# A change to a kernel

A Trainium2 kernel in raw Bass. Each change is traced through the code before it is run; then its result is given, and at the end why.

## The inputs

From the reference program:

~~~python
kernel_name = 'mk_decoder_postln_d1_seqx_r8_d62d4e'
~~~

The reference program's inputs, by name, type and shape:

~~~text
x: float32 [64, 128, 128]
ctx_768: float32 [64, 77, 96]
L0_attn_attention_mask: float32 [4, 128]
L0_attn_rel_embeddings: float32 [64, 128]
L0_attn_Wq: float32 [128, 128]
L0_attn_bq: float32 [128]
L0_attn_Wk: float32 [128, 128]
L0_attn_bk: float32 [128]
L0_attn_Wv: float32 [128, 128]
L0_attn_bv: float32 [128]
L0_attn_Wo: float32 [128, 128]
L0_attn_bo: float32 [128]
L0_attn_ln_scale: float32 [128]
L0_attn_ln_bias: float32 [128]
L0_xattn_W_d2v: float32 [128, 96]
L0_xattn_b_d2v: float32 [128]
L0_xattn_W_img: float32 [128, 128]
L0_xattn_b_img: float32 [128]
L0_xattn_W_txt: float32 [128, 128]
L0_xattn_b_txt: float32 [128]
L0_xattn_W_att0: float32 [64, 128]
L0_xattn_b_att0: float32 [64]
L0_xattn_W_att1: float32 [64, 128]
L0_xattn_b_att1: float32 [64]
L0_xattn_W_f1: float32 [512, 256]
L0_xattn_b_f1: float32 [512]
L0_xattn_W_f2: float32 [128, 512]
L0_xattn_b_f2: float32 [128]
L0_ffn_Wg: float32 [4, 128, 4]
L0_ffn_bg: float32 [4, 4]
L0_ffn_W1: float32 [4, 128, 512]
L0_ffn_b1: float32 [4, 512]
L0_ffn_W2: float32 [4, 512, 128]
L0_ffn_b2: float32 [4, 128]
~~~

## The kernel

This version passes the check below. Parts that the changes do not touch are left out, as marked.

~~~python
import math
from contextlib import ExitStack
import numpy as np
import concourse.bass as bass
from concourse import mybir
F32 = mybir.dt.float32
F16 = mybir.dt.float16
BF16 = mybir.dt.bfloat16
ALU = mybir.AluOpType
ACT = mybir.ActivationFunctionType
AX_X = mybir.AxisListType.X
AX_XY = mybir.AxisListType.XY
RMAX = bass.bass_isa.ReduceOp.max
P = 128
B, S, H = 64, 128, 128
NB = 4
NBLK = B // NB
TOK = NB * S
# ... lines 19 to 23 left out
HG = 4
UNITS = NB * NH // HG
# ... lines 26 to 46 left out
class Count:
    def __init__(self, sem, per, credit=0):
        self.sem, self.per, self.credit = sem, per, credit
    def at(self, i, n):
        return i * self.per + (n + self.credit)
# ... lines 52 to 62 left out
    out, at = [], 0
# ... lines 64 to 68 left out
        at = end
    return out
def hold(eng, spare, sem, value):
    eng.wait_ge(sem, value)
    eng.sem_inc(spare, 1)
# ... lines 74 to 82 left out
def attention_stage(nc, held, dr, X):
    with ExitStack() as ctx:
        def sb(name, shape, dt=F32):
            return ctx.enter_context(nc.sbuf_tensor("a_" + name, shape, dt))
        def bank(name, dt=F32):
            return ctx.enter_context(nc.psum_tensor("a_" + name, [P, 512], dt))
        def sem(name):
            return held.enter_context(nc.semaphore("a_" + name))
        Wq, Wk, Wv, Wo = (sb(n, [P, H]) for n in ("Wq", "Wk", "Wv", "Wo"))
        bq, bk = sb("bq", [P, 1]), sb("bk", [P, 1])
# ... lines 93 to 95 left out
        half = sb("half", [P, NB])
# ... lines 97 to 102 left out
        QH, QL, KH, KL = (sb(n, [P, TOK], F16) for n in ("QH", "QL", "KH", "KL"))
# ... lines 104 to 108 left out
        POS = sb("POS", [P, 2, ROWX, S])
        VN = sb("VN", [P, NB, NH, DH])
        V = sb("V", [P, NB, NH, DH + 1])
        T = sb("T", [P, 3, HG, S])
# ... lines 113 to 118 left out
        XO, XL, R = (sb(n, [P, NB, H]) for n in ("XO", "XL", "R"))
        st = sb("st", [P, NB, 6])
        mv = sb("mv", [P, NB, 2])
        rstd = sb("rstd", [P, NB])
        flat = POS[:, :, :, :].rearrange("p f x r -> p (f x r)")
# ... lines 124 to 156 left out
        t_ok = Count(sem("t_ok"), UNITS, credit=2)
# ... lines 158 to 166 left out
        x_ok = Count(sem("x_ok"), 2)
        r_ok = Count(sem("r_ok"), 1, credit=1)
        link_s = Count(sem("link"), 7, credit=1)
        var_ok = Count(sem("var_ok"), 2)
        rstd_ok = Count(sem("rstd_ok"), 2)
        spare_pool, spare_dve, spare_sp = sem("spare_pool"), sem("spare_dve"), sem("spare_sp")
        block = ctx.enter_context(nc.Block())
        c2p_col, p2c_col = position_buckets()
        loads = [(dr["rel"], rel), (dr["Wk"], Wk[:, :]), (dr["bk"].rearrange("(p a) -> p a", a=1), bk[:, :])]
# ... lines 176 to 437 left out
        def _(act):
# ... lines 439 to 464 left out
            def exponentials(i, u):
                act.wait_ge(t_ok.sem, t_ok.at(i, u + 1))
                act.wait_ge(et_ps.sem, et_ps.at(i, u - 2))
                for h in range(HG):
                    last = act.activation(E[:, u % 3, h, :], T[:, u % 3, h, :], ACT.Exp, bias=nm[:, u % 3, h:h + 1],
                                          scale=-1.0)
# ... lines 471 to 513 left out
        def _(dve):
# ... lines 515 to 715 left out
                            evacuate(i, 1, c)
                    if u == UNITS + TAIL - 1:
                        output_sum(i)
            body(0, first=True)
            with dve.Fori(1, NBLK - 1) as i:
                body(i)
# ... lines 722 to 727 stand in the diff
MAGIC = 12582912.0
FFN = 512
# ... lines 730 to 736 stand in the diff
            return ctx.enter_context(nc.sbuf_tensor("b_" + name, shape, dt))
        def bank(name, dt=F32):
            return ctx.enter_context(nc.psum_tensor("b_" + name, [P, 2048 // mybir.dt.size(dt)], dt))
        def sem(name):
            used.append(ctx.enter_context(nc.semaphore("b_" + name)))
            return used[-1]
        VIS = sb("VIS", [P, B, CTX])
        IMG = sb("IMG", [P, B, CTX])
        KT = [VIS, sb("KT1", [P, B, CTX])]
        shape = {"d2v": (P, 1, DIN), "img": (P, 1, H), "txt": (P, 1, H), "att0": (H // 2, 1, H),
                 "att1": (H // 2, 1, H), "f1": (P, OC, 2 * H), "f2": (P, 1, FFN)}
        def views(tile, dt):
            flat, at, out = tile[:, :, :].rearrange("p b c -> p (b c)"), 0, {}
            if dt != F32:
                flat = flat.bitcast(dt)
            for n in QUANT:
                m, c, k = shape[n]
                out[n] = flat[0:m, at:at + c * k].rearrange("p (c k) -> p c k", c=c)
# ... lines 755 to 757 left out
        QT = {"d2v": sb("QTd2v", [P, 1, P], BF16), "img": sb("QTimg", [P, 1, P], BF16),
              "txt": sb("QTtxt", [P, 1, P], BF16), "att0": sb("QTatt0", [P, 1, P], BF16),
              "att1": sb("QTatt1", [P, 1, P], BF16), "f1": sb("QTf1", [P, 2, FFN], BF16),
              "f2": sb("QTf2", [P, OC, P], BF16)}
        col = {n: sb("c" + n, [P, 1]) for n in ("d2v", "img", "txt", "att0", "att1")}
        bf1 = sb("bf1", [P, OC])
        att_all = sb("att_all", [P, 2, H // 2])
        bf2_all = sb("bf2_all", [P, H])
        wsum = sb("wsum", [P, 7])
        wscale, whalf, wneg = (sb(n, [P, 7]) for n in ("wscale", "whalf", "wneg"))
        ones = sb("ones", [P, P])
        identb = sb("identb", [P, P], BF16)
        ident = sb("ident", [P, P])
        QN = ("ctx", "vis", "img", "x", "cat", "h")
# ... lines 772 to 778 stand in the diff
        r32 = sb("r32", [P, 4, TOK])
        qb = sb("qb", [P, 4, TOK], BF16)
        qT = sb("qT", [P, 4, TOK], BF16)
        FU = sb("FU", [P, 4, NB, S])
        T = sb("T", [P, 4, NB, CTX])
        A = sb("A", [P, 4, NB, CTX])
        AT = sb("AT", [P, 4, NB, S])
# ... lines 786 to 788 left out
        QF = IMG[:, :, :].rearrange("p b d -> p (b d)").bitcast(BF16)[:, 0:B * S].rearrange("p (b s) -> p b s", b=B)
        HR = KT[0][:, :, :].rearrange("p b d -> p (b d)")[:, 0:2 * OC * TOK].rearrange("p (j c t) -> p j c t", j=2, c=OC)
        QH = KT[1][:, :, :].rearrange("p b d -> p (b d)").bitcast(BF16)[:, 0:2 * OC * TOK]\
            .rearrange("p (j c t) -> p j c t", j=2, c=OC)
        R = AT[:, 0:2, :, :]
        st = sb("st", [P, 2, NB, 6])
        mv = sb("mv", [P, 2, NB, 2])
        rstd = sb("rstd", [P, 2, NB])
        half = sb("half", [P, NB])
        weights, loaded, consts = sem("weights"), sem("loaded"), sem("consts")
        spare_pool, spare_dve, spare_act = sem("spare_pool"), sem("spare_dve"), sem("spare_act")
        bk = [bank(f"b{n}") for n in range(8)]
        loads = []
# ... lines 802 to 816 left out
        with nc.Block() as block:
# ... lines 818 to 821 left out
            def _(sp):
                with nc.allow_non_contiguous_dma(reason="bias columns, once"):
                    for k, (src, dst) in enumerate(loads):
                        sp.dma_start(dst, src).then_inc(weights if k < len(QUANT) else loaded, 16)
            @block.gpsimd
            def _(pool):
                identity(pool, ident[:, :], P, consts, 0)
                pool.memset(ones[:, :], 1.0).then_inc(consts, 1)
                pool.memset(half[:, :], -0.5).then_inc(consts, 1)
                pool.wait_ge(consts, 4)
                pool.tensor_copy(identb[:, :], ident[:, :]).then_inc(consts, 1)
# ... lines 833 to 865 left out
            def _(pe):
                pe.wait_ge(w_sum, 1)
                pe.wait_ge(consts, 5)
                pe.matmul(bk[0][:, 0:7], ones[:, :], wsum[:, :], start=True, stop=True).then_inc(w_tot, 1)
                pe.wait_ge(w_q, 7)
                for t, (name, c, k) in enumerate(tiles):
                    m, n = Wn[name].shape[0], min(P, Wn[name].shape[2] - k * P)
                    if t >= 8:
                        pe.wait_ge(w_cp, t - 7)
                    pe.transpose(bk[t % 8][0:n, 0:m // 2].bitcast(BF16), Wb[name][:, c, k * P:k * P + n],
                                 identb[0:m, 0:m]).then_inc(w_ps, 1)
            @block.scalar
            def _(act):
                for t, (name, c, k) in enumerate(tiles):
                    m, n = Wn[name].shape[0], min(P, Wn[name].shape[2] - k * P)
                    dst = QT[name][0:n, k, c * P:c * P + m]
                    act.wait_ge(w_ps, t + 1)
                    src = bk[t % 8][0:n, 0:m // 2].bitcast(BF16)
                    if m < P:
                        act.activation(QT[name][0:n, 0, m:2 * m], src, ACT.Copy)
                    act.activation(dst, src, ACT.Copy).then_inc(w_cp, 1)
        def amax(block, q, src, w=None, more=()):
            red, tot, chain = sem(f"red{q}"), sem(f"tot{q}"), sem(f"qchain{q}")
            @block.gpsimd
            def _(pool):
                pool.wait_ge(red, 1)
                pool.partition_all_reduce(gm[:, q:q + 1], am[:, q:q + 1], P, RMAX).then_inc(tot, 1)
# ... lines 893 to 911 left out
        def linear_pass(tag, q, src, src_rows, width, transposed, weight, dst):
            r_ok, q_ok, t_ps, t_ok, m_ps = (Count(sem(tag + n), 4) for n in ("r_ok", "q_ok", "t_ps", "t_ok", "m_ps"))
            m_ok = Count(sem(tag + "m_ok"), 4, credit=4)
            cols = NB * width
            with nc.Block() as block:
                @block.vector
                def _(dve):
                    with dve.Fori(0, NBLK // 4) as i:
                        for j in range(4):
                            hold(dve, spare_dve, m_ok.sem, m_ok.at(i, j - 3))
                            dve.tensor_scalar(r32[0:src_rows, j, 0:cols].rearrange("p (b d) -> p b d", b=NB),
                                              src[0:src_rows, bass.ds((i * 4 + j) * NB, NB), :],
                                              qi[0:src_rows, q:q + 1], MAGIC, ALU.mult, ALU.add).then_inc(r_ok.sem, 1)
                        for j in range(4):
                            dve.wait_ge(r_ok.sem, r_ok.at(i, j + 1))
                            dve.tensor_scalar(qb[0:src_rows, j, 0:cols], r32[0:src_rows, j, 0:cols], MAGIC, 127.0,
                                              ALU.subtract, ALU.min).then_inc(q_ok.sem, 1)
# ... lines 929 to 950 left out
                def _(act):
                    jw = QUANT.index(weight)
                    act.sem_inc(m_ok.sem, m_ok.credit)
                    with act.Fori(0, NBLK // 4) as i:
# ... lines 955 to 961 left out
                        for j in range(4):
                            act.wait_ge(m_ps.sem, m_ps.at(i, j + 1))
                            act.activation(dst[:, bass.ds((i * 4 + j) * NB, NB), :],
                                           bk[4 + j][:, 0:CB4].rearrange("p (b c) -> p b c", b=NB),
                                           ACT.Identity, bias=col[weight][:, :],
                                           scale=sc[:, jw:jw + 1]).then_inc(m_ok.sem, 1)
# ... lines 968 to 976 left out
            def _(dve):
                dve.reduce_sum(avg[:, :], IMG[:, :, :], AX_X).then_inc(avg_ok, 1)
                dve.wait_ge(avg_ok, 1)
                dve.tensor_scalar(avg[:, :], avg[:, :], 1.0 / CTX, None, ALU.mult).then_inc(avg_ok, 1)
                dve.wait_ge(avg_ok, 2)
            amax(block, 2, IMG[:, :, :], w=(3, 4))
        r_ok, q_ok, m_ps = (Count(sem("k_" + n), 4) for n in ("r_ok", "q_ok", "m_ps"))
# ... lines 984 to 1006 left out
            def _(pe):
                with pe.Fori(0, NBLK // 4) as i:
                    for j in range(4):
                        pe.wait_ge(q_ok.sem, q_ok.at(i, j + 1))
                        pe.wait_ge(m_ok.sem, m_ok.at(i, j - 1))
                        at = 3 * (j % 2)
                        for l in range(2):
                            pe.matmul(bk[at + l][:, 0:CB4], QT[f"att{l}"][:, 0, :], qb[:, j, 0:CB4], start=True, stop=True)
                        for b in range(NB):
                            for l in range(2):
                                last = pe.matmul(bk[at + 2][0:CTX, b * H + l * H // 2:b * H + (l + 1) * H // 2],
                                                 qb[:, j, b * CTX:(b + 1) * CTX], QT[f"att{l}"][:, 0, 0:H // 2],
                                                 start=True, stop=True)
                        last.then_inc(m_ps.sem, 1)
            @block.scalar
            def _(act):
                act.sem_inc(m_ok.sem, m_ok.credit)
                with act.Fori(0, NBLK // 4) as i:
                    for j in range(4):
                        at = 3 * (j % 2)
                        act.wait_ge(kv_ok.sem, kv_ok.at(i, j - 3))
                        act.wait_ge(m_ps.sem, m_ps.at(i, j + 1))
                        for l in range(2):
                            act.activation(KB[0:CTX, j, l, :, :],
                                           bk[at + 2][0:CTX, :].rearrange("p (b l d) -> p b l d", b=NB, l=2)[:, :, l, :],
                                           ACT.Identity, scale=sc[0:CTX, 3 + l:4 + l])
                        for l in range(2):
                            last = act.activation(KT[l][:, bass.ds((i * 4 + j) * NB, NB), :],
                                                  bk[at + l][:, 0:CB4].rearrange("p (b c) -> p b c", b=NB),
                                                  ACT.Identity, bias=col[f"att{l}"][:, :], scale=sc[:, 3 + l:4 + l])
                        last.then_inc(m_ok.sem, 1)
# ... lines 1038 to 1041 left out
        r_ok, q_ok, t_ps, t_ok, f_ps, f_ok = (Count(sem("t_" + n), 4) for n in
# ... lines 1043 to 1046 left out
        with nc.Block() as block:
            @block.gpsimd
            def _(pool):
                with pool.Fori(0, NBLK // 4) as i:
                    for l in range(2):
                        for j in range(4):
                            if l == 0:
                                hold(pool, spare_pool, q_ok.sem, q_ok.at(i, j + 1))
                            else:
                                hold(pool, spare_pool, v_ps.sem, v_ps.at(i, j + 1))
                            for d in range(2):
                                last = pool.tensor_copy(KK[0:CTX, j, :, d * H // 2:(d + 1) * H // 2],
                                                        KV[l][0:CTX, bass.ds((i * 4 + j) * NB, NB), :])
                            last.then_inc(kk.sem, 1)
            @block.vector
            def _(dve):
                with dve.Fori(0, NBLK // 4) as i:
# ... lines 1064 to 1071 left out
                    for l in range(2):
# ... lines 1073 to 1091 left out
                        for j in range(4):
# ... lines 1093 to 1098 left out
                            dve.scalar_tensor_tensor(dst, bk[j][:, :], 0.1, src,
                                                     ALU.mult, ALU.add).then_inc(u_ok.sem, 1)
            @block.tensor
            def _(pe):
                with pe.Fori(0, NBLK // 4) as i:
                    for j in range(4):
                        pe.wait_ge(q_ok.sem, q_ok.at(i, j + 1))
# ... lines 1106 to 1108 left out
                        last.then_inc(t_ps.sem, 1)
                    for j in range(4):
                        pe.wait_ge(t_ok.sem, t_ok.at(i, j + 1))
# ... lines 1112 to 1139 left out
            def _(act):
                with act.Fori(0, NBLK // 4) as i:
                    for j in range(4):
                        act.wait_ge(t_ps.sem, t_ps.at(i, j + 1))
                        act.activation(qT[:, j, :], bk[j][:, 0:TOK // 2].bitcast(BF16), ACT.Copy).then_inc(t_ok.sem, 1)
                    for j in range(4):
                        act.wait_ge(f_ps.sem, f_ps.at(i, j + 1))
                        act.activation(FU[:, j, :, :].rearrange("p b s -> p (b s)"), bk[4 + j][:, :], ACT.Identity,
                                       bias=col["txt"][:, :], scale=sc[:, 2:3]).then_inc(f_ok.sem, 1)
                    for l in range(2):
                        for j in range(4):
                            n = 4 * l + j + 1
                            act.wait_ge(su_ok.sem, su_ok.at(i, n))
                            act.activation(A[:, j, :, :], T[:, j, :, :], ACT.Exp, scale=EMB_SCALE).then_inc(e_ok.sem, 1)
                        for j in range(4):
                            n = 4 * l + j + 1
# ... lines 1156 to 1162 stand in the diff
        hm_ok = Count(sem("h_max"), 1)
        def hidden(pe, blk, oc, dst):
            pe.matmul(dst, QT["f1"][:, 0, oc * P:(oc + 1) * P], QF[:, bass.ds(blk * NB, NB), :], start=True, stop=False)
            return pe.matmul(dst, QT["f1"][:, 1, oc * P:(oc + 1) * P],
# ... lines 1167 to 1172 stand in the diff
                dve.tensor_scalar(flat, flat, qi[:, 4:5], MAGIC, ALU.mult, ALU.add).then_inc(quant, 1)
                dve.tensor_scalar(qavg32[:, :], avg[:, :], qi[:, 4:5], MAGIC, ALU.mult, ALU.add).then_inc(quant, 1)
                dve.memset(HM[:, :], -3.0e38).then_inc(quant, 1)
                dve.wait_ge(quant, 3)
                dve.tensor_scalar(QF[:, :, :].rearrange("p b s -> p (b s)"), flat, MAGIC, 127.0,
                                  ALU.subtract, ALU.min).then_inc(quant, 1)
                dve.tensor_scalar(qavg[:, :], qavg32[:, :], MAGIC, 127.0, ALU.subtract, ALU.min).then_inc(quant, 1)
                dve.sem_inc(hr_ok.sem, hr_ok.credit)
                with dve.Fori(0, NBLK // 2) as i:
                    for n in range(2 * OC):
                        dve.wait_ge(h_ps.sem, h_ps.at(i, n + 1))
                        dve.reduce_max(hm[:, n:n + 1], bk[n][:, :], AX_X).then_inc(hr_ok.sem, 1)
                    dve.wait_ge(hr_ok.sem, hr_ok.at(i, 2 * OC))
                    dve.tensor_tensor(HM[:, :], HM[:, :], hm[:, :], ALU.max).then_inc(hm_ok.sem, 1)
                    hold(dve, spare_dve, hm_ok.sem, hm_ok.at(i, 1))
            @block.tensor
            def _(pe):
                pe.wait_ge(quant, 5)
                with pe.Fori(0, NBLK // 2) as i:
                    for n in range(2 * OC):
                        hold(pe, spare_act, hr_ok.sem, hr_ok.at(i, n + 1 - 2 * OC))
                        hidden(pe, i * 2 + n // OC, n % OC, bk[n][:, :]).then_inc(h_ps.sem, 1)
        with nc.Block() as block:
            hv = sem("hv")
            @block.scalar
            def _(act):
                for n in range(2 * OC):
                    act.activation(hm[:, n:n + 1], HM[:, n:n + 1], ACT.Relu, bias=bf1[:, n % OC:n % OC + 1],
                                   scale=sc[:, 5:6]).then_inc(hv, 1)
            @block.vector
# ... lines 1203 to 1220 stand in the diff
                    for n in range(2 * OC):
                        hold(pe, spare_act, hr_ok.sem, hr_ok.at(i, 2 * OC * nxt + n + 1 - OC))
                        blk = ((i + 1) & (NBLK // 2 - 1)) * 2 + n // OC if nxt else n // OC
                        hidden(pe, blk, n % OC, bk[n % OC][:, :]).then_inc(h_ps.sem, 1)
                pe.sem_inc(t_ps.sem, t_ps.credit)
                hidden_chunks(0, 0)
                with pe.Fori(0, NBLK // 2) as i:
                    for j in range(2):
                        pe.wait_ge(q_ok.sem, q_ok.at(i, (j + 1) * OC))
                        for t in range(NB):
                            for oc in range(OC):
                                last = pe.matmul(bk[4 + j][:, t * H:(t + 1) * H], QH[:, j, oc, t * S:(t + 1) * S],
                                                 QT["f2"][:, oc, :], start=oc == 0, stop=oc == OC - 1)
                        last.then_inc(y_ps.sem, 1)
                    hidden_chunks(i, 1)
                    for j in range(2):
                        pe.wait_ge(t_ok.sem, t_ok.at(i, j - 1))
                        pe.wait_ge(n_ok.sem, n_ok.at(i, j + 1))
                        for t in range(NB):
                            last = pe.transpose(bk[6 + j][:, t * S:(t + 1) * S], R[:, j, t, :], ident[:, :])
                        last.then_inc(t_ps.sem, 1)
            @block.scalar
            def _(act):
                def relus(i, nxt):
# ... lines 1245 to 1288 stand in the diff
                        hold(dve, spare_dve, st_ok.sem, st_ok.at(i, n))
                        for t in range(NB):
                            last = dve.bn_aggr(mv[:, j, t, :], st[:, j, t, :])
                        last.then_inc(mv_ok.sem, 1)
                        dve.wait_ge(mv_ok.sem, mv_ok.at(i, n))
# ... lines 1294 to 1313 stand in the diff
        def bank(name, dt=F32):
# ... lines 1315 to 1323 stand in the diff
        bg_all = sb("bg_all", [P, ROUNDS, EXPERTS])
        b2 = sb("b2", [P, EXPERTS])
        ident = sb("ident", [P, P])
        below = sb("below", [P, NB, EXPERTS, EXPERTS])
        euler = sb("euler", [P, NB * EXPERTS])
        Ch, Cl = (sb(n, [P, 2, TOK], F16) for n in ("Ch", "Cl"))
# ... lines 1330 to 1336 left out
        CWB = sb("CWB", [P, 2, EXPERTS, TOK])
        HF = sb("HF", [P, 4, TOK])
        Hh, Hl = (sb(n, [P, 2, OC, TOK], F16) for n in ("Hh", "Hl"))
        ACC = sb("ACC", [P, 2, TOK])
        PR = sb("PR", [P, 2, TOK])
        bH = [bank(f"H{n}") for n in range(4)]
        bY = [bank(f"Y{n}") for n in range(2)]
# ... lines 1344 to 1352 stand in the diff
        LOADS = 16 * len(loads)
        with nc.Block() as block:
            @block.sync
            def _(sp):
                with nc.allow_non_contiguous_dma(reason="small weights and biases, once"):
                    for src, dst in loads:
                        sp.dma_start(dst, src).then_inc(loaded, 16)
            @block.gpsimd
            def _(pool):
                identity(pool, ident[:, :], P, consts, 0)
                pool.memset(below[:, :, :, :], 1.0).then_inc(consts, 1)
                pool.memset(euler[:, :], math.e).then_inc(consts, 1)
                pool.wait_ge(consts, 4)
                pool.affine_select(out=below[:, :, :, :], in_=below[:, :, :, :], compare_op=ALU.is_ge, fill=0.0,
                                   base=-1, pattern=[[0, NB], [1, EXPERTS], [-1, EXPERTS]],
                                   channel_multiplier=0).then_inc(consts, 1)
            @block.vector
# ... lines 1370 to 1376 stand in the diff
                        f, h, l = ((t[tuple([slice(None)] * dims)] for t in (full, hi, lo)))
                        f, h, l = (t.rearrange(flat[dims]) for t in (f, h, l))
                        if stage == 0:
                            ins = dve.tensor_scalar(f, f, WSCALE, None, ALU.mult)
                        elif stage == 1:
                            ins = dve.tensor_copy(h, f)
                        else:
                            ins = dve.tensor_tensor(l, f, h, ALU.subtract)
                        ins.then_inc(chain, 1)
                        n += 1
                    if stage == 0:
                        dve.tensor_scalar(b2[:, :], b2[:, :], WSCALE, None, ALU.mult).then_inc(chain, 1)
                        n += 1
                    dve.wait_ge(chain, n)
        def pairs(name, credit=0):
            return Count(sem(name), 2, credit)
        def groups(name, credit=0):
            return Count(sem(name), GROUPS, credit)
        def chunks(name, credit=0):
# ... lines 1396 to 1398 left out
        rows_in, b_in = Count(sem("rows_in"), 32), Count(sem("b_in"), 2 * 16 * EXPERTS)
        y_ps, p_ok, y_ok = groups("y_ps", credit=1), groups("p_ok", credit=2), groups("y_ok", credit=GROUPS)
        h_ps, hf_ok, hh_ok, hl_ok = (chunks(n, c) for n, c in (("h_ps", 0), ("hf_ok", 0), ("hh_ok", 4), ("hl_ok", 4)))
        route = Count(sem("route"), 2 * 10)
        PASSES = ROUNDS * PAIRED
# ... lines 1404 to 1411 left out
        def up(pe, n, g, f):
# ... lines 1413 to 1417 left out
            pe.matmul(dst, W1l[:, e, cols], Ch[:, j, :], start=False, stop=True).then_inc(h_ps.sem, 1)
        def down(pe, n, g, f):
# ... lines 1420 to 1427 left out
            if f == OC - 1:
                last.then_inc(y_ps.sem, 1)
# ... lines 1430 to 1443 left out
        with nc.Block() as block:
# ... lines 1445 to 1461 left out
            def high_half(act, n, m):
                if not isinstance(n, int):
                    act.wait_ge(h_ps.sem, h_ps.at(n, max(OC, 16 * (m - 1))))
                    act.wait_ge(y_ok.sem, y_ok.at(n, 1 - GROUPS))
                act.activation(Ch[:, m % 2, :], CUR[:, tokens(n, m)], ACT.Copy).then_inc(ch_ok.sem, 1)
            def hidden(act, n, g, f):
                k = g * OC + f
                act.wait_ge(h_ps.sem, h_ps.at(n, k + 1))
                act.wait_ge(hl_ok.sem, hl_ok.at(n, k - 3))
                act.activation(HF[:, k % 4, :], bH[k % 4][:, :], ACT.Gelu_apprx_tanh,
                               bias=b1[:, g % EXPERTS, f:f + 1], scale=1.0 / WSCALE).then_inc(hf_ok.sem, 1)
                if g >= 1 and f == 0:
                    act.wait_ge(y_ps.sem, y_ps.at(n, g - 1))
                act.activation(Hh[:, g % 2, f, :], bH[k % 4][:, :], ACT.Gelu_apprx_tanh,
                               bias=b1[:, g % EXPERTS, f:f + 1], scale=1.0 / WSCALE).then_inc(hh_ok.sem, 1)
# ... lines 1477 to 1483 left out
            def _(act):
                act.sem_inc(hh_ok.sem, hh_ok.credit)
                high_half(act, 0, 0)
                for f in range(OC):
                    hidden(act, 0, 0, f)
                gate_rows_copy(act, 0, 0)
                with act.Fori(0, PASSES) as n:
                    for g in range(1, GROUPS + 1):
                        m, stage = 1 + (g - 1) // EXPERTS, (g - 1) % EXPERTS
                        for f in range(OC):
                            if (stage, f) == (0, 0):
                                high_half(act, n, m)
                            if (stage, f) == (2, 2):
                                gate_rows_copy(act, n, m)
                            hidden(act, n, g, f)
            @block.sync
            def _(sp):
                def spread(n, m):
                    hold(sp, spare_sp, ct_ok.sem, ct_ok.at(n, m + 1))
                    if not isinstance(n, int):
                        hold(sp, spare_sp, b_in.sem, b_in.at(n, 16 * EXPERTS * m))
                        hold(sp, spare_sp, p_ok.sem, p_ok.at(n, EXPERTS * (m - 1)))
                    sp.dma_start(rows[m % 2].rearrange("t e p -> (t e) p"), CWR[:, m % 2, :])\
                        .then_inc(rows_in.sem, 16)
                    hold(sp, spare_sp, rows_in.sem, rows_in.at(n, 16 * (m + 1)))
                    for e in range(EXPERTS):
                        sp.dma_start(CWB[:, m % 2, e, :].rearrange("p (t s) -> p t s", t=NB),
                                     rows[m % 2:m % 2 + 1, :, e, :].to_broadcast([P, NB, P])).then_inc(b_in.sem, 16)
                spread(0, 0)
# ... lines 1513 to 1518 stand in the diff
                    pool.wait_ge(d_ok.sem, d_ok.at(n, m + 1))
                    pool.tensor_tensor(EX[:, :, :].rearrange("p t e -> p (t e)"), euler[:, :],
                                       D[:, :, :].rearrange("p t e -> p (t e)"), ALU.pow).then_inc(ex_ok.sem, 1)
                exponentials(0, 0)
                with pool.Fori(0, PASSES) as n:
                    for m in (1, 2):
                        exponentials(n, m)
            @block.vector
            def _(dve):
                dve.sem_inc(hl_ok.sem, hl_ok.credit)
                dve.sem_inc(p_ok.sem, p_ok.credit)
                dve.sem_inc(y_ok.sem, y_ok.credit)
                def col(t):
                    return t.rearrange("p (t a) -> p t a", a=1).to_broadcast([P, NB, EXPERTS])
                def routing(n, m, part):
# ... lines 1534 to 1541 left out
                    if part == 0:
# ... lines 1543 to 1547 left out
                        dve.tensor_tensor(D[:, :, :], LG[:, :, :], col(mxl[:, :]), ALU.subtract).then_inc(d_ok.sem, 1)
# ... lines 1549 to 1559 left out
                    if part == 3:
                        link(dve.reciprocal(ril[:, :], sml[:, :]))
                        dve.wait_ge(ct_ps.sem, ct_ps.at(n, m))
                        dve.tensor_tensor(CWN[:, :, :], CW[:, :, :], col(ril[:, :]), ALU.mult).then_inc(cw_ok.sem, 1)
# ... lines 1564 to 1567 left out
                def hidden_low(n, g, f):
                    k = g * OC + f
                    dve.wait_ge(hh_ok.sem, hh_ok.at(n, k + 1))
                    if g >= 1 and f == 0:
                        dve.wait_ge(y_ps.sem, y_ps.at(n, g - 1))
# ... lines 1573 to 1600 left out
def output_stage(nc, held, X, CUR, out):
    with ExitStack() as ctx:
        def sb(name, shape, dt=F32):
            return ctx.enter_context(nc.sbuf_tensor("d_" + name, shape, dt))
        def sem(name):
            return held.enter_context(nc.semaphore("d_" + name))
        ident = sb("ident", [P, P])
        half = sb("half", [P, NB])
        CB = sb("CB", [P, 2, TOK])
        R = sb("R", [P, 2, NB, H])
        O = sb("O", [P, 2, NB, H])
        st = sb("st", [P, 2, NB, 6])
        mv = sb("mv", [P, 2, NB, 2])
        rstd = sb("rstd", [P, 2, NB])
        bT = [ctx.enter_context(nc.psum_tensor(f"d_T{n}", [P, 512], F32)) for n in range(2)]
        consts, spare_dve, spare_act = sem("consts"), sem("spare_dve"), sem("spare_act")
        cb_ok, t_ps, x_ok, st_ok, mv_ok, var_ok, rstd_ok, n_ok = (
# ... lines 1618 to 1621 left out
        with nc.Block() as block:
            @block.gpsimd
            def _(pool):
                identity(pool, ident[:, :], P, consts, 0)
                pool.memset(half[:, :], -0.5).then_inc(consts, 1)
                pool.wait_ge(consts, 3)
                with pool.Fori(0, PAIRED) as i:
                    for j in range(2):
                        pool.wait_ge(var_ok.sem, var_ok.at(i, j + 1))
                        pool.tensor_tensor(rstd[:, j, :], rstd[:, j, :], half[:, :], ALU.pow).then_inc(rstd_ok.sem, 1)
            @block.scalar
            def _(act):
                with act.Fori(0, PAIRED) as i:
                    for j in range(2):
                        act.wait_ge(t_ps.sem, t_ps.at(i, j - 1))
                        act.activation(CB[:, j, :], CUR[:, bass.ds((i * 2 + j) * TOK, TOK)], ACT.Copy)\
                            .then_inc(cb_ok.sem, 1)
            @block.tensor
            def _(pe):
                pe.wait_ge(consts, 3)
                pe.sem_inc(t_ps.sem, t_ps.credit)
                with pe.Fori(0, PAIRED) as i:
                    for j in range(2):
                        pe.wait_ge(cb_ok.sem, cb_ok.at(i, j + 1))
                        hold(pe, spare_act, x_ok.sem, x_ok.at(i, j - 1))
                        for t in range(NB):
                            last = pe.transpose(bT[j][:, t * S:(t + 1) * S], CB[:, j, t * S:(t + 1) * S], ident[:, :])
                        last.then_inc(t_ps.sem, 1)
            @block.vector
            def _(dve):
                dve.sem_inc(x_ok.sem, x_ok.credit)
                dve.sem_inc(n_ok.sem, n_ok.credit)
                with dve.Fori(0, PAIRED) as i:
                    for j in range(2):
                        n = j + 1
                        dve.wait_ge(t_ps.sem, t_ps.at(i, n))
                        dve.wait_ge(n_ok.sem, n_ok.at(i, j - 1))
                        dve.tensor_tensor(R[:, j, :, :], bT[j][:, :].rearrange("p (b h) -> p b h", b=NB),
                                          X[:, bass.ds((i * 2 + j) * NB, NB), :], ALU.add).then_inc(x_ok.sem, 1)
                        dve.wait_ge(x_ok.sem, x_ok.at(i, n))
                        for t in range(NB):
                            last = dve.bn_stats(st[:, j, t, :], R[:, j, t, :])
                        last.then_inc(st_ok.sem, 1)
                        hold(dve, spare_dve, st_ok.sem, st_ok.at(i, n))
                        for t in range(NB):
                            last = dve.bn_aggr(mv[:, j, t, :], st[:, j, t, :])
                        last.then_inc(mv_ok.sem, 1)
                        dve.wait_ge(mv_ok.sem, mv_ok.at(i, n))
                        dve.tensor_scalar(rstd[:, j, :], mv[:, j, :, 1], 1e-5, None, ALU.add).then_inc(var_ok.sem, 1)
                    for j in range(2):
                        dve.wait_ge(rstd_ok.sem, rstd_ok.at(i, j + 1))
                        dve.wait_ge(stored[j].sem, stored[j].at(i, 0))
                        for t in range(NB):
                            last = dve.tensor_scalar(O[:, j, t, :], R[:, j, t, :], mv[:, j, t, 0:1],
                                                     rstd[:, j, t:t + 1], ALU.subtract, ALU.mult)
                        last.then_inc(n_ok.sem, 1)
            @block.sync
            def _(sp):
                for j in range(2):
                    sp.sem_inc(stored[j].sem, stored[j].credit)
                with sp.Fori(0, PAIRED) as i:
                    for j in range(2):
                        sp.wait_ge(n_ok.sem, n_ok.at(i, j + 1))
                        sp.dma_start(out_rows[:, bass.ds((i * 2 + j) * NB, NB), :], O[:, j, :, :])\
                            .then_inc(stored[j].sem, 16)
                for j in range(2):
                    sp.wait_ge(stored[j].sem, 16 * (PAIRED + 1))
def build(nc, a, out):
    dr = dict(a)
    for group in ("L0_attn_", "L0_xattn_", "L0_ffn_"):
        dr.update({k[len(group):]: v for k, v in a.items() if k.startswith(group)})
    dr["rel"] = dr["rel_embeddings"]
    with ExitStack() as ctx:
# ... lines 1695 to 1702 stand in the diff
    import concourse.bacc as _bacc
    from concourse import mybir as _mybir
    from concourse.bass_utils import run_bass_kernel_spmd as _run
    nc = _bacc.Bacc("TRN2", target_bir_lowering=False, num_devices=1)
    arrays, aps = {}, {}
    for name, value in inputs.items():
# ... lines 1709 to 1712 left out
    out = nc.dram_tensor("out", (B, S, H), _mybir.dt.float32, kind="ExternalOutput").ap()
# ... lines 1714 to 1716 left out
~~~

## The check

Each version is built for the chip and then run in the instruction-level simulator with its race detector on. The run must end, and the outputs must be finite and agree with the reference within bounds. A version can fail by a data race, a semaphore race, a deadlock, NaN or inf, wrong values, a read of memory that it has not written, or a refusal by the build. The simulator fills memory that was never written with NaN and refuses most reads of bytes that still belong to an earlier tile. The race detector takes semaphore waits and drains, with what follows from them, as order. Queue order serves between TensorE's matmuls and transposes, except in the row-tile case below; on another engine it does not order a compute instruction's write after an earlier compute instruction's read, whatever the distance. It also counts as data races, when nothing orders them, two engines on one PSUM bank and 32-partition quadrant, reads included; two matmuls from different row tiles of one tiling mode into one bank and quadrant; and two Pool instructions in which different Q7 cores both read or both write the same 16 partitions, the cores being counted from each operand's start partition. A wait on an engine's compute instruction covers its earlier compute instructions. Most reads of SBUF or PSUM bytes last written under another tensor's name are refused, padding included.

## Change 1, to the kernel above

~~~diff
--- before.py
+++ after.py
@@ -722,6 +722,16 @@
             body(NBLK - 1, last=True)
             for k in range(len(NORM_STEPS)):
                 norm_step(NBLK - 1, k)
+ROUNDS, EXPERTS = 4, 4
+WSCALE = 256.0
+def expert_weights(SH):
+    n = EXPERTS * FFN
+    flat = SH[:, :]
+    half = flat[:, 2 * n:4 * n].bitcast(F16)
+    full = [flat[:, 0:n], flat[:, n:2 * n]]
+    high = [half[:, 0:n], half[:, n:2 * n]]
+    low = [half[:, 2 * n:3 * n], half[:, 3 * n:4 * n]]
+    return full, high, low
 CTX, DIN = 77, 96
 CB4 = NB * CTX
 PITCH = 80
@@ -730,7 +740,7 @@
 OC = FFN // P
 EMB_SCALE = 1.0 / math.sqrt(H)
 QUANT = ("d2v", "img", "txt", "att0", "att1", "f1", "f2")
-def cross_attention_stage(nc, held, dr, X, CUR):
+def cross_attention_stage(nc, held, dr, X, CUR, SH):
     used = []
     with ExitStack() as ctx:
         def sb(name, shape, dt=F32):
@@ -772,7 +782,7 @@
         am, gm, qs, qi = (sb(n, [P, 6]) for n in ("am", "gm", "qs", "qi"))
         sc = sb("sc", [P, 7])
         C = CUR[:, 0:B * DIN].rearrange("p (b d) -> p b d", b=B)
-        KV = [sb(f"KV{l}", [P, B, H // 2]) for l in range(2)]
+        KV = [SH[:, l * B * H // 2:(l + 1) * B * H // 2].rearrange("p (b d) -> p b d", b=B) for l in range(2)]
         avg = sb("avg", [P, B])
         qavg = sb("qavg", [P, B], BF16)
         qavg32 = sb("qavg32", [P, B])
@@ -1156,7 +1166,15 @@
                             act.wait_ge(at_ps.sem, at_ps.at(i, n))
                             act.activation(AT[0:CTX, j, :, :].rearrange("p b s -> p (b s)"), bk[4 + j][0:CTX, :],
                                            ACT.Copy).then_inc(at_ok.sem, 1)
+        fetched, parts = sem("fetched"), sem("parts")
+        full, high, low = expert_weights(SH)
         with nc.Block() as block:
+            @block.sync
+            def _(sp):
+                sp.dma_start(full[0].rearrange("p (e f) -> p e f", e=EXPERTS), dr["W1"].rearrange("e h f -> h e f"))\
+                    .then_inc(fetched, 16)
+                sp.dma_start(full[1].rearrange("p (e c h) -> p e c h", e=EXPERTS, c=OC),
+                             dr["W2"].rearrange("e (c p) h -> p e c h", p=P)).then_inc(fetched, 16)
             amax(block, 4, FUALL[:, :].rearrange("p (b s) -> p b s", b=B), w=(5,), more=(avg[:, :],))
         quant = sem("quant")
         h_ps, hr_ok = Count(sem("h_ps"), 2 * OC), Count(sem("h_red"), 2 * OC, credit=2 * OC)
@@ -1167,6 +1185,18 @@
                              qavg[:, bass.ds(blk * NB, NB)].rearrange("p (b a) -> p b a", a=1)
                              .to_broadcast([P, NB, S]), start=False, stop=True)
         with nc.Block() as block:
+            @block.gpsimd
+            def _(pool):
+                pool.wait_ge(fetched, 32)
+                for w in full:
+                    pool.tensor_scalar(w, w, WSCALE, 1.0, ALU.mult, ALU.mult).then_inc(parts, 1)
+                pool.wait_ge(parts, 2)
+                for w, hi in zip(full, high):
+                    pool.tensor_copy(hi, w).then_inc(parts, 1)
+                pool.wait_ge(parts, 4)
+                for w, hi, lo in zip(full, high, low):
+                    pool.tensor_tensor(lo, w, hi, ALU.subtract).then_inc(parts, 1)
+                pool.wait_ge(parts, 6)
             @block.vector
             def _(dve):
                 flat = FUALL[:, :]
@@ -1203,18 +1233,30 @@
             def _(dve):
                 dve.wait_ge(hv, 2 * OC)
             amax(block, 5, hm[:, :].rearrange("p (a c) -> p a c", a=1), w=(6,))
-        h_ps, hr_ok, r_ok, q_ok = (Count(sem("y_" + n), 2 * OC, credit=c) for n, c in
-                                   (("h_ps", 0), ("hr_ok", OC), ("r_ok", 0), ("q_ok", 0)))
-        y_ps, s_ok, x_ok, st_ok, mv_ok, var_ok, rstd_ok, n_ok = (
-            Count(sem("y_" + n), 2) for n in ("y_ps", "s_ok", "x_ok", "st_ok", "mv_ok", "var_ok", "rstd_ok", "n_ok"))
-        t_ps, t_ok, xw_ok = (Count(sem("y_" + n), 2, credit=2) for n in ("t_ps", "t_ok", "xw_ok"))
+        h_ps, hr_ok, q_ok = (Count(sem("y_" + n), 2 * OC, credit=c) for n, c in
+                             (("h_ps", 0), ("hr_ok", OC), ("q_ok", 0)))
+        y_ps, st_ok, mv_ok, var_ok, rstd_ok, nb_ok, n_ok, xf_ok = (
+            Count(sem("y_" + n), 2) for n in ("y_ps", "st_ok", "mv_ok", "var_ok", "rstd_ok", "nb_ok", "n_ok", "xf_ok"))
+        t_ps, t_ok, xw_ok, s_ok = (Count(sem("y_" + n), 2, credit=2) for n in ("t_ps", "t_ok", "xw_ok", "s_ok"))
+        folded = sem("y_folded")
+        XF = T[:, :, :, :].rearrange("p j b c -> p (j b c)")[:, 0:2 * TOK].rearrange("p (j b h) -> p j b h", j=2, b=NB)
+        nb = sb("nb", [P, 2, NB])
+        hscale, hbias = sb("hscale", [P, 1]), sb("hbias", [P, OC])
         with nc.Block() as block:
             @block.gpsimd
             def _(pool):
                 with pool.Fori(0, NBLK // 2) as i:
                     for j in range(2):
+                        hold(pool, spare_pool, s_ok.sem, s_ok.at(i, j - 1))
+                        pool.tensor_tensor(XF[:, j, :, :], X[:, bass.ds((i * 2 + j) * NB, NB), :],
+                                           bf2_all[:, :].rearrange("p (a h) -> p a h", a=1).to_broadcast([P, NB, H]),
+                                           ALU.add).then_inc(xf_ok.sem, 1)
+                    for j in range(2):
                         pool.wait_ge(var_ok.sem, var_ok.at(i, j + 1))
                         pool.tensor_tensor(rstd[:, j, :], rstd[:, j, :], half[:, :], ALU.pow).then_inc(rstd_ok.sem, 1)
+                    for j in range(2):
+                        hold(pool, spare_pool, n_ok.sem, n_ok.at(i, j + 1))
+                        pool.tensor_copy(X[:, bass.ds((i * 2 + j) * NB, NB), :], R[:, j, :, :]).then_inc(xw_ok.sem, 1)
             @block.tensor
             def _(pe):
                 def hidden_chunks(i, nxt):
@@ -1245,44 +1287,45 @@
                     for n in range(2 * OC):
                         j, oc = n // OC, n % OC
                         act.wait_ge(h_ps.sem, h_ps.at(i, 2 * OC * nxt + n + 1))
-                        act.activation(HR[:, j, oc, :], bk[oc][:, :], ACT.Relu, bias=bf1[:, oc:oc + 1],
-                                       scale=sc[:, 5:6]).then_inc(hr_ok.sem, 1)
+                        act.activation(HR[:, j, oc, :], bk[oc][:, :], ACT.Relu, bias=hbias[:, oc:oc + 1],
+                                       scale=hscale[:, :]).then_inc(hr_ok.sem, 1)
                 act.sem_inc(t_ok.sem, t_ok.credit)
-                act.sem_inc(xw_ok.sem, xw_ok.credit)
                 act.sem_inc(hr_ok.sem, hr_ok.credit)
+                act.wait_ge(folded, 2)
                 relus(0, 0)
                 with act.Fori(0, NBLK // 2) as i:
                     relus(i, 1)
                     for j in range(2):
+                        act.wait_ge(nb_ok.sem, nb_ok.at(i, j + 1))
+                        for t in range(NB):
+                            last = act.activation(R[:, j, t, :], R[:, j, t, :], ACT.Identity,
+                                                  bias=nb[:, j, t:t + 1], scale=rstd[:, j, t:t + 1])
+                        last.then_inc(n_ok.sem, 1)
+                    for j in range(2):
                         act.wait_ge(t_ps.sem, t_ps.at(i, j + 1))
                         act.activation(CUR[:, bass.ds((i * 2 + j) * TOK, TOK)], bk[6 + j][:, :], ACT.Copy)\
                             .then_inc(t_ok.sem, 1)
-                        act.activation(X[:, bass.ds((i * 2 + j) * NB, NB), :], R[:, j, :, :], ACT.Copy)\
-                            .then_inc(xw_ok.sem, 1)
             @block.vector
             def _(dve):
+                dve.tensor_tensor(hscale[:, :], sc[:, 5:6], qi[:, 5:6], ALU.mult).then_inc(folded, 1)
+                dve.tensor_scalar(hbias[:, :], bf1[:, :], qi[:, 5:6], None, ALU.mult).then_inc(folded, 1)
+                dve.sem_inc(s_ok.sem, s_ok.credit)
+                dve.sem_inc(xw_ok.sem, xw_ok.credit)
                 with dve.Fori(0, NBLK // 2) as i:
                     for j in range(2):
                         for oc in range(OC):
-                            n = j * OC + oc + 1
-                            dve.wait_ge(hr_ok.sem, hr_ok.at(i, n))
-                            dve.tensor_scalar(HR[:, j, oc, :], HR[:, j, oc, :], qi[:, 5:6], MAGIC,
-                                              ALU.mult, ALU.add).then_inc(r_ok.sem, 1)
-                            dve.wait_ge(r_ok.sem, r_ok.at(i, n))
-                            dve.tensor_scalar(QH[:, j, oc, :], HR[:, j, oc, :], MAGIC, 127.0,
-                                              ALU.subtract, ALU.min).then_inc(q_ok.sem, 1)
+                            dve.wait_ge(hr_ok.sem, hr_ok.at(i, j * OC + oc + 1))
+                            dve.tensor_scalar(QH[:, j, oc, :], HR[:, j, oc, :], MAGIC, MAGIC,
+                                              ALU.add, ALU.subtract).then_inc(q_ok.sem, 1)
                     for j in range(2):
-                        r = R[:, j, :, :]
                         n = j + 1
                         hold(dve, spare_dve, t_ps.sem, t_ps.at(i, j - 1))
                         hold(dve, spare_dve, xw_ok.sem, xw_ok.at(i, j - 1))
+                        hold(dve, spare_dve, xf_ok.sem, xf_ok.at(i, n))
                         dve.wait_ge(y_ps.sem, y_ps.at(i, n))
-                        dve.scalar_tensor_tensor(r, bk[4 + j][:, :].rearrange("p (b h) -> p b h", b=NB), sc[:, 6:7],
-                                                 bf2_all[:, :].rearrange("p (a h) -> p a h", a=1).to_broadcast([P, NB, H]),
-                                                 ALU.mult, ALU.add).then_inc(s_ok.sem, 1)
-                        dve.wait_ge(s_ok.sem, s_ok.at(i, n))
-                        dve.tensor_tensor(r, r, X[:, bass.ds((i * 2 + j) * NB, NB), :], ALU.add).then_inc(x_ok.sem, 1)
-                        dve.wait_ge(x_ok.sem, x_ok.at(i, n))
+                        dve.scalar_tensor_tensor(R[:, j, :, :], bk[4 + j][:, :].rearrange("p (b h) -> p b h", b=NB),
+                                                 sc[:, 6:7], XF[:, j, :, :], ALU.mult, ALU.add).then_inc(s_ok.sem, 1)
+                        hold(dve, spare_dve, s_ok.sem, s_ok.at(i, n))
                         for t in range(NB):
                             last = dve.bn_stats(st[:, j, t, :], R[:, j, t, :])
                         last.then_inc(st_ok.sem, 1)
@@ -1294,20 +1337,16 @@
                         dve.tensor_scalar(rstd[:, j, :], mv[:, j, :, 1], 1e-5, None, ALU.add).then_inc(var_ok.sem, 1)
                     for j in range(2):
                         dve.wait_ge(rstd_ok.sem, rstd_ok.at(i, j + 1))
-                        for t in range(NB):
-                            last = dve.tensor_scalar(R[:, j, t, :], R[:, j, t, :], mv[:, j, t, 0:1],
-                                                     rstd[:, j, t:t + 1], ALU.subtract, ALU.mult)
-                        last.then_inc(n_ok.sem, 1)
+                        dve.scalar_tensor_tensor(nb[:, j, :], mv[:, j, :, 0], -1.0, rstd[:, j, :],
+                                                 ALU.mult, ALU.mult).then_inc(nb_ok.sem, 1)
         with nc.Block() as block:
             @block.sync
             def _(sp):
                 for s in used:
                     sp.sem_clear(s)
-ROUNDS, EXPERTS = 4, 4
-WSCALE = 256.0
 GROUPS = 2 * EXPERTS
 PAIRED = NBLK // 2
-def experts_stage(nc, held, dr, CUR):
+def experts_stage(nc, held, dr, CUR, SH):
     with ExitStack() as ctx:
         def sb(name, shape, dt=F32):
             return ctx.enter_context(nc.sbuf_tensor("c_" + name, shape, dt))
@@ -1315,9 +1354,9 @@
             return ctx.enter_context(nc.psum_tensor("c_" + name, [P, 2048 // mybir.dt.size(dt)], dt))
         def sem(name):
             return held.enter_context(nc.semaphore("c_" + name))
-        W1, W2 = sb("W1", [P, EXPERTS, FFN]), sb("W2", [P, EXPERTS, OC, H])
-        W1h, W1l = (sb(n, [P, EXPERTS, FFN], F16) for n in ("W1h", "W1l"))
-        W2h, W2l = (sb(n, [P, EXPERTS, OC, H], F16) for n in ("W2h", "W2l"))
+        full, high, low = expert_weights(SH)
+        W1h, W1l = (w[0].rearrange("p (e f) -> p e f", e=EXPERTS) for w in (high, low))
+        W2h, W2l = (w[1].rearrange("p (e c h) -> p e c h", e=EXPERTS, c=OC) for w in (high, low))
         Wg = sb("Wg", [P, ROUNDS, EXPERTS])
         Wgh, Wgl = (sb(n, [P, ROUNDS, EXPERTS], F16) for n in ("Wgh", "Wgl"))
         b1 = sb("b1", [P, EXPERTS, OC])
@@ -1344,9 +1383,7 @@
         bG = bank("G")
         loaded, consts, chain = sem("loaded"), sem("consts"), sem("chain")
         spare_dve, spare_act, spare_sp = sem("spare_dve"), sem("spare_act"), sem("spare_sp")
-        loads = [(dr["W1"].rearrange("e h f -> h e f"), W1[:, :, :]),
-                 (dr["W2"].rearrange("e (c p) h -> p e c h", p=P), W2[:, :, :, :]),
-                 (dr["Wg"].rearrange("r h e -> h r e"), Wg[:, :, :]),
+        loads = [(dr["Wg"].rearrange("r h e -> h r e"), Wg[:, :, :]),
                  (dr["b1"].rearrange("e (c p) -> p e c", p=P), b1[:, :, :]),
                  (dr["bg"].rearrange("(a r) e -> a r e", a=1).to_broadcast([P, ROUNDS, EXPERTS]), bg_all[:, :, :]),
                  (dr["b2"].rearrange("e h -> h e"), b2[:, :])]
@@ -1370,7 +1407,7 @@
             def _(dve):
                 dve.wait_ge(loaded, LOADS)
                 flat = {4: "p a b c -> p (a b c)", 3: "p a b -> p (a b)"}
-                parts = [(W1, W1h, W1l, 3), (W2, W2h, W2l, 4), (Wg, Wgh, Wgl, 3)]
+                parts = [(Wg, Wgh, Wgl, 3)]
                 n = 0
                 for stage in range(3):
                     for full, hi, lo, dims in parts:
@@ -1513,6 +1550,7 @@
                 with sp.Fori(0, PASSES) as n:
                     for m in (1, 2):
                         spread(n, m)
+                sp.wait_ge(b_in.sem, b_in.at(PASSES, 16 * EXPERTS))
             @block.gpsimd
             def _(pool):
                 def exponentials(n, m):
@@ -1695,8 +1733,9 @@
         X = ctx.enter_context(nc.sbuf_tensor("X", [P, B, H], F32))
         attention_stage(nc, ctx, dr, X)
         CUR = ctx.enter_context(nc.sbuf_tensor("CUR", [P, B * S], F32))
-        cross_attention_stage(nc, ctx, dr, X, CUR)
-        experts_stage(nc, ctx, dr, CUR)
+        SH = ctx.enter_context(nc.sbuf_tensor("SH", [P, 2 * B * H // 2], F32))
+        cross_attention_stage(nc, ctx, dr, X, CUR, SH)
+        experts_stage(nc, ctx, dr, CUR, SH)
         output_stage(nc, ctx, X, CUR, out)
 def kernel(**inputs):
     import numpy as _np
~~~

### Trace

1. Hunks in order.
- New `expert_weights(SH)`: views of SH, with n = 2048.
- `cross_attention_stage` gains SH; KV[0] and KV[1] become SH[:, 0:4096] and SH[:, 4096:8192].
- The `amax` 4 block gains two SP DMAs into `full`, on semaphore `fetched`.
- The QF block gains a Pool program that scales and splits the weights (`parts`).
- The last cross-attention loop changes:
  - semaphores `r_ok`, `x_ok` go; `nb_ok`, `xf_ok`, `folded` come; `s_ok` gets credit 2;
  - XF lies in T; `nb`, `hscale`, `hbias` are new;
  - Pool makes X+bf2 and copies R to X; ACT normalises R; the DVE rounding becomes one instruction.
- The experts stage drops W1/W2 tensors, their loads and their conversion, and takes views of SH. SP gains a last wait on `b_in`.
- `build` allocates SH.

2. Layout of SH. Its width is 2*64*128//2 = 8192 fp32, 32 KiB. `full` takes elements 0..4095. `flat[:, 2 * n:4 * n]` is elements 4096..8191, which is 8192 F16 values: high in 0..4095, low in 4096..8191. Nothing overlaps, and the last slice ends at 4n = 8192. The two former KV tensors were 16 KiB each, so the cross stage grows only by `nb` (32 B), `hscale` (4 B) and `hbias` (16 B). The experts stage loses 8+8+4*4 = 32 KiB and carries SH's 32 KiB. Totals cannot be formed from the printed lines, and growth is small.

3. Does the DMA overwrite KV while it is still read? KV's printed reads are Pool's `KV[l][0:CTX, ...]` copies in the preceding Block. The DMA stands in a later Block, and the stage already relies on Block ends to separate aliases such as HR on VIS. The `amax` in the same block reads FUALL and `avg`. FUALL's definition is left out; it has B*S columns, while each old KV tensor had B*H//2, so it cannot have been a view of one KV. No printed line conflicts.

4. Weight split. `pool.wait_ge(fetched, 32)` needs both DMAs' full 16, the count that the Trainium skill's DMA page requires for landed data. The two scalings bring `parts` to 2, the copies to 4, the subtractions to 6, each stage after a wait. A Pool instruction therefore never depends on an unwaited predecessor. The high bytes are written as F16 under SH before `tensor_tensor` reads them. All operands start at partition 0 in SBUF. The experts stage reads SH in a later block, and Pool waits for 6 first. Values are W*256, its F16 rounding and the residue, as before.

5. Experts stage remainder. `LOADS = 16 * len(loads)` follows the shorter list. In the conversion, `parts` has one entry and `n` is counted. The loop's `full` is local to `_`, so W1h etc. keep their views. SP's new wait: per = 2*16*4 = 128; `b_in.at(PASSES, 64)` = 128*32+64 = 4160. `spread` adds 64, run 1+2*32 = 65 times: 4160. It is met exactly, after SP's own DMAs, so it ends.

6. Folded constants. DVE writes `hscale` and `hbias` with two increments of `folded`; ACT waits for 2 before `relus(0, 0)`. qi column 5 and sc column 5 come from earlier blocks. relu(s*x+b)*q equals relu(s*q*x+b*q) for positive q, so HR holds the scaled hidden. Then `MAGIC, MAGIC, ALU.add, ALU.subtract` rounds in fp32, the DVE's internal precision by the Trainium skill's VectorE page. Is dropping `min 127` harmful? The largest value is 127 within a few ulps if `amax` sets q from the maximum (its lines are left out), and that rounds to 127. A rare tie may move by one level, far below a systematic error.

7. HR reuse without `r_ok`. `relus(i, 1)` writes HR after `h_ps`; PE issues those matmuls after `q_ok.at(i, (j + 1) * OC)` for j = 0 and 1. All eight QH instructions have then finished reading HR. QH is rewritten in the next trip after DVE waited for `y_ps`. Closed.

8. XF. T has 4*4*77 = 1232 columns; XF uses 1024. T's printed users end in an earlier block. Pool's hold is `s_ok.at(i, j - 1)` = 2i+j+1: trip 0 asks for 1 and 2, met by DVE's credit 2; trip 1 asks for 3 and 4, met once DVE has read XF[0] and XF[1]; trip 7 asks for 15 and 16. DVE holds `xf_ok.at(i, n)` before reading. Its own `s_ok.at(i, n)` = 2i+n+2 includes the credit: 3 and 4 in trip 0. The instruction has one PSUM input and one SBUF input, and computes y*sc+(X+bf2).

9. X rewritten by Pool after Pool read it: is the write after read ordered? Queue order would not do. The copy waits on `n_ok.at(i, j + 1)`; ACT incremented that after `nb_ok`, DVE incremented that after its `s_ok` wait, which follows `xf_ok`. Pool's read is complete by that chain. X rows of other trips are disjoint.

10. R. DVE writes it, `bn_stats` reads it, ACT rewrites it in place, then PE and Pool read it. `bn_stats` is covered by the `st_ok` hold ahead of `nb_ok`. PE and Pool wait for `n_ok`. The next write holds `t_ps.at(i, j - 1)` and `xw_ok.at(i, j - 1)`: in trip 1, j=0 both want 3, credit 2 plus the first transpose group or the first Pool copy. Trip 7, j=1 wants 16 of each. Both readers are covered.

11. `xw_ok` is credited by DVE but incremented by Pool. Can two increments meet one wait? DVE's waits for 1 and 2 in trip 0 follow its own credit in its stream. Pool's first increment needs `n_ok` 1, hence `nb_ok` 1, which DVE issues after both waits. The wait for 3 then has one possible increment. No race.

12. `nb`, `mv`, `rstd`. `nb` = (mean * -1) * rstd is issued after `rstd_ok`; ACT gives R*rstd - mean*rstd, the same normalisation. ACT's read of Pool's rstd is covered through DVE's wait. Rewriting `mv`, `rstd` or `nb` in the next trip follows the `t_ps` hold, which follows PE's `n_ok` wait, hence ACT's reads and DVE's `nb` instruction for that j. The pow's read is behind `rstd_ok`.

13. Deadlock. One trip: Pool XF 0,1; DVE QH; PE y matmuls, hidden chunks; ACT relus; DVE stats; Pool pow; DVE `nb`; ACT normalise; PE transposes; ACT CUR and Pool copies. ACT's relus wait only for `hidden_chunks`, which precedes PE's `n_ok` wait, and PE's `hr_ok` holds need only earlier relus. PE's second `t_ok.at(0, 0)` is 2, from credit. Next-trip DVE holds on `t_ps`, `xw_ok` and `xf_ok` need only this trip's transposes and copies plus Pool's next XF, whose `s_ok` was met. No cycle.

14. PSUM. bk[4+j] is rewritten after the next trip's `q_ok`, which DVE issues after its `s_ok` hold; bk[6+j] keeps `t_ok`; bk[0..3] keep `hr_ok`. DVE reads 4 and 5 only, ACT 0..3 and 6, 7. No shared bank.

15. Semaphore clears. The new names pass through `sem`, so `used` covers them. The clears remain in their own last Block, and `fetched` has been waited in full.

16. Weighing. The riskiest access is Pool's write of X behind its own earlier read; it closes at `hold(pool, spare_pool, n_ok.sem, n_ok.at(i, j + 1))`. Next is the DMA over KV[0], closed by the Block boundary. What stays open is small: hidden space totals and left-out definitions. The forecast is a pass.

Verdict before the run: it passes the check (chance of passing: 85 in 100).

### Result

The version passed the check. It also gave the right result on a Trainium2 chip.

## Why change 1 passed

A near version failed with a data race:

~~~text
RaceCondition: Single-core race (core 0)
WRITE(d_st) without proper synchronization with prior op WRITE(c_CWB) that updates c_b_in to 4144, but this WRITE only waited on c_b_in >= 4096. The prior op is SDMA packets on HWDGE queue of SP (qSPDynamicHW) engines 0,1,2,3,4,5,6,7,8,9,10,11,12,13,14,15 (#746 on engine 0).
Prior Instruction I-7743 :  SP DMACopy out=[dt.float32@c_CWB_set+1024:[[4096, 128], [128, 4], [1, 128]]] in=[dt.float32@c_rows_set+256:[[0, 128], [512, 4], [1, 128]]] queue=qSPDynamicHW mode=Copy oob_is_err=True cce_op=AluOpType.bypass single_packet=False ant_dge_precooked=True  update:S[c_b_in]+=16
[cut]
~~~

From that version to this one:

~~~diff
--- before.py
+++ after.py
@@ -1551,4 +1551,5 @@
                     for m in (1, 2):
                         spread(n, m)
+                sp.wait_ge(b_in.sem, b_in.at(PASSES, 16 * EXPERTS))
             @block.gpsimd
             def _(pool):
~~~

The easiest place to break is the experts stage's last prefetch. SP runs `spread` 1+2*32 = 65 times, each adding 4*16 = 64 to `b_in`, so the total is 4160. The final `spread` holds only `b_in` >= 31*128+128 = 4096 before issuing its own four broadcasts, and no printed line after it waited for those in the near version.

Its message shows the consequence. The DMA into `c_CWB_set+1024` (e = 2, 2*512 elements) brings `b_in` to 4096+48 = 4144, while a write of `d_st` is ordered only by 4096. The output stage reuses bytes that a DMA may still be filling.

`sp.wait_ge(b_in.sem, b_in.at(PASSES, 16 * EXPERTS))` waits for 32*128+64 = 4160, so all four DMAs have landed before SP ends its block. The rule is the message's: a tensor's end does not order its outstanding DMA. The Trainium skill's DMA page adds that only the full count means landed data.

The kernel before the change lacked that wait too. Likely the 32 KiB of W1, W2 and their halves, entered first, protected it: the `d_` tensors, about 13 KiB, fell on them instead of on CWB. Moving the weights to SH took that cushion away.

The trace in hindsight. The forecast was right. Step 5 decided it: it recounted 65 times 64 as 4160 and found the new wait met exactly. It took the line only as something that must end, not as the order between the last CWB broadcasts and the output stage's tensors. Step 16 then ranked Pool's write of X and the DMA over KV[0] as riskiest, so the real risk was left unnamed.

Step 3 rested on FUALL's left-out definition and step 6 on `amax`'s left-out lines. The pass settles the space totals in step 2, and in the simulator the order of the KV bytes and the dropped `min`. The chip run gave the right result as well.

To carry over. When a change removes or moves tensors of a stage, list the DMAs whose last issue has no consumer, and check that something waits for their full count before the next stage's tensors take those bytes.
